# Pacing of the key/value row gathers on the GpSimd queue in the layer-0 edge-score phase

A Trainium2 kernel in raw Bass, reviewed for correctness before it was run.

## The reference

~~~python
import numpy as np
import jax
import jax.numpy as jnp
def _softmax(x, axis=-1):
    return jax.nn.softmax(x, axis=axis)
def _gelu(x):
    return jax.nn.gelu(x, approximate=True)
def _silu(x):
    return jax.nn.silu(x)
def _sigmoid(x):
    return jax.nn.sigmoid(x)
def _layernorm(x, axis=-1, eps=1e-05):
    m = jnp.mean(x, axis=axis, keepdims=True)
    v = jnp.var(x, axis=axis, keepdims=True)
    return (x - m) / jnp.sqrt(v + eps)
def _scatter_add(tgt, idx, src, axis=0):
    return tgt.at[idx].add(src)
def _segment_sum(src, seg, n):
    return jax.ops.segment_sum(src, seg, n)
kernel_name = 'mk_gnn_resnorm_d2_gnn_r8_3cdf98'
def setup_inputs(seed: int=0):
    np.random.seed(seed)
    _w = jnp.asarray
    def _rec_inputs():
        import jax
        import jax.numpy as jnp
        _gk = jax.random.key(seed)
        x = -0.0003713 + 1 * jax.random.normal(jax.random.fold_in(_gk, 1), (12500, 256), jnp.float32)
        src = jax.random.randint(jax.random.fold_in(_gk, 2), (200000,), 0, 12500, jnp.int32)
        dst = jax.random.randint(jax.random.fold_in(_gk, 3), (200000,), 0, 12500, jnp.int32)
        _o = jnp.argsort(dst, stable=True)
        src = src[_o]
        dst = dst[_o]
        edge_type_64 = jax.random.randint(jax.random.fold_in(_gk, 12), (200000,), 0, 64, jnp.int32)
        return (x, src, dst, edge_type_64)
    x, src, dst, edge_type_64 = _rec_inputs()
    def _L0_gnn_setup():
        import jax, jax.numpy as jnp
        import numpy as np
        N_NODES = 6250
        N_EDGES = 62500
        IN_DIM = 256
        HID = 64
        HEADS = 4
        N_REL = 64
        key = jax.random.key(seed)
        ks = jax.random.split(key, 16)
        s = 0.02
        return {'node_features': jax.random.normal(ks[0], (N_NODES, IN_DIM), jnp.float32), 'edge_index': jax.random.randint(ks[1], (2, N_EDGES), 0, N_NODES, jnp.int32), 'edge_relations': jax.random.randint(ks[2], (N_EDGES,), 0, N_REL, jnp.int32), 'query_emb': jax.random.normal(ks[3], (IN_DIM,), jnp.float32), 'Wq': jax.random.normal(ks[4], (IN_DIM, HID * HEADS), jnp.float32) * s, 'bq': jnp.zeros((HID * HEADS,), jnp.float32), 'Wk': jax.random.normal(ks[5], (IN_DIM, HID * HEADS), jnp.float32) * s, 'bk': jnp.zeros((HID * HEADS,), jnp.float32), 'Wv': jax.random.normal(ks[6], (IN_DIM, HID * HEADS), jnp.float32) * s, 'bv': jnp.zeros((HID * HEADS,), jnp.float32), 'rel_w': jax.random.normal(ks[7], (N_REL, HID), jnp.float32) * s, 'Wo': jax.random.normal(ks[8], (HID * HEADS, IN_DIM), jnp.float32) * s, 'bo': jnp.zeros((IN_DIM,), jnp.float32), 'gamma': jnp.ones((IN_DIM,), jnp.float32), 'beta': jnp.zeros((IN_DIM,), jnp.float32)}
    _L0_gnn_all = _L0_gnn_setup()
    _L0_gnn_in = {k: v for k, v in _L0_gnn_all.items() if k in ('query_emb', 'Wq', 'bq', 'Wk', 'bk', 'Wv', 'bv', 'rel_w', 'Wo', 'bo', 'gamma', 'beta')}
    del _L0_gnn_all
    def _L1_gnn_setup():
        import jax, jax.numpy as jnp
        import numpy as np
        N = 1250
        E = 40000
        D = 256
        key = jax.random.key(seed)
        ks = jax.random.split(key, 10)
        s = 1.0 / np.sqrt(D)
        return {'x0': jax.random.normal(ks[0], (N, D), jnp.float32), 'edge_index': jax.random.randint(ks[1], (2, E), 0, N, jnp.int32), 'W1': jax.random.normal(ks[2], (D, D), jnp.float32) * s, 'b1': jax.random.normal(ks[3], (D,), jnp.float32) * s, 'W2': jax.random.normal(ks[4], (D, D), jnp.float32) * s, 'b2': jax.random.normal(ks[5], (D,), jnp.float32) * s, 'wa1': jax.random.normal(ks[6], (D,), jnp.float32) * s, 'ba1': jax.random.normal(ks[7], (1,), jnp.float32) * s, 'wa2': jax.random.normal(ks[8], (D,), jnp.float32) * s, 'ba2': jax.random.normal(ks[9], (1,), jnp.float32) * s}
    _L1_gnn_all = _L1_gnn_setup()
    _L1_gnn_in = {k: v for k, v in _L1_gnn_all.items() if k in ('W1', 'b1', 'W2', 'b2', 'wa1', 'ba1', 'wa2', 'ba2')}
    del _L1_gnn_all
    return {'x': x, 'src': src, 'dst': dst, 'edge_type_64': edge_type_64, 'L0_gnn_query_emb': _L0_gnn_in['query_emb'], 'L0_gnn_Wq': _L0_gnn_in['Wq'], 'L0_gnn_bq': _L0_gnn_in['bq'], 'L0_gnn_Wk': _L0_gnn_in['Wk'], 'L0_gnn_bk': _L0_gnn_in['bk'], 'L0_gnn_Wv': _L0_gnn_in['Wv'], 'L0_gnn_bv': _L0_gnn_in['bv'], 'L0_gnn_rel_w': _L0_gnn_in['rel_w'], 'L0_gnn_Wo': _L0_gnn_in['Wo'], 'L0_gnn_bo': _L0_gnn_in['bo'], 'L0_gnn_gamma': _L0_gnn_in['gamma'], 'L0_gnn_beta': _L0_gnn_in['beta'], 'L1_gnn_W1': _L1_gnn_in['W1'], 'L1_gnn_b1': _L1_gnn_in['b1'], 'L1_gnn_W2': _L1_gnn_in['W2'], 'L1_gnn_b2': _L1_gnn_in['b2'], 'L1_gnn_wa1': _L1_gnn_in['wa1'], 'L1_gnn_ba1': _L1_gnn_in['ba1'], 'L1_gnn_wa2': _L1_gnn_in['wa2'], 'L1_gnn_ba2': _L1_gnn_in['ba2']}
def reference(x, src, dst, edge_type_64, L0_gnn_query_emb, L0_gnn_Wq, L0_gnn_bq, L0_gnn_Wk, L0_gnn_bk, L0_gnn_Wv, L0_gnn_bv, L0_gnn_rel_w, L0_gnn_Wo, L0_gnn_bo, L0_gnn_gamma, L0_gnn_beta, L1_gnn_W1, L1_gnn_b1, L1_gnn_W2, L1_gnn_b2, L1_gnn_wa1, L1_gnn_ba1, L1_gnn_wa2, L1_gnn_ba2):
    import jax
    import jax.numpy as jnp
    def _L0_gnn_ref(node_features, edge_index, edge_relations, query_emb, Wq, bq, Wk, bk, Wv, bv, rel_w, Wo, bo, gamma, beta):
        import jax, jax.numpy as jnp
        import numpy as np
        N_NODES = 6250
        N_EDGES = 62500
        IN_DIM = 256
        HID = 64
        HEADS = 4
        N_REL = 64
        N = node_features.shape[0]
        D = rel_w.shape[1]
        H = Wq.shape[1] // D
        enh = node_features + 0.1 * query_emb[None, :]
        Q = (enh @ Wq + bq).reshape(N, H, D)
        K = (enh @ Wk + bk).reshape(N, H, D)
        V = (enh @ Wv + bv).reshape(N, H, D)
        src, dst = (edge_index[0], edge_index[1])
        rel = rel_w[edge_relations]
        mod_k = K[src] + 0.2 * rel[:, None, :]
        scores = jnp.einsum('ehd,ehd->eh', Q[dst], mod_k) / D ** 0.5
        seg_max = jax.ops.segment_max(scores, dst, num_segments=N)
        ex = jnp.exp(scores - seg_max[dst])
        denom = jax.ops.segment_sum(ex, dst, num_segments=N)
        w = ex / denom[dst]
        agg = jax.ops.segment_sum(w[:, :, None] * V[src], dst, num_segments=N)
        deg = jax.ops.segment_sum(jnp.ones((src.shape[0],), jnp.float32), dst, num_segments=N)
        msgs = jnp.where(deg[:, None, None] > 0, agg, V)
        out = msgs.reshape(N, H * D) @ Wo + bo
        x = out + node_features
        mu = jnp.mean(x, axis=-1, keepdims=True)
        var = jnp.var(x, axis=-1, keepdims=True)
        return (x - mu) / jnp.sqrt(var + 1e-05) * gamma + beta
    def _L1_gnn_ref(x0, edge_index, W1, b1, W2, b2, wa1, ba1, wa2, ba2):
        import jax, jax.numpy as jnp
        import numpy as np
        N = 1250
        E = 40000
        D = 256
        n = x0.shape[0]
        leaky = lambda v: jax.nn.leaky_relu(v, 0.2)
        x0_i = leaky(x0 @ W1 + b1)
        x0_j = leaky(x0 @ W2 + b2)
        a1 = x0_i @ wa1 + ba1[0]
        a2 = x0_j @ wa2 + ba2[0]
        row, col = (edge_index[0], edge_index[1])
        att = jax.nn.sigmoid(a1[row] + a2[col])
        msg = att[:, None] * x0_j[col]
        out = jax.ops.segment_sum(msg, row, num_segments=n)
        return out + x0
    edge_index = jnp.stack([src, dst])
    x = _layernorm(x + _L0_gnn_ref(x, edge_index, edge_type_64, L0_gnn_query_emb, L0_gnn_Wq, L0_gnn_bq, L0_gnn_Wk, L0_gnn_bk, L0_gnn_Wv, L0_gnn_bv, L0_gnn_rel_w, L0_gnn_Wo, L0_gnn_bo, L0_gnn_gamma, L0_gnn_beta), axis=-1)
    x = _layernorm(x + _L1_gnn_ref(x, edge_index, L1_gnn_W1, L1_gnn_b1, L1_gnn_W2, L1_gnn_b2, L1_gnn_wa1, L1_gnn_ba1, L1_gnn_wa2, L1_gnn_ba2), axis=-1)
    return x
_drawn_inputs = setup_inputs
def setup_inputs(seed=0):
    import zlib
    import numpy as np
    out = dict(_drawn_inputs(seed))
    spreads = {'L0_gnn_bq': (0.0, 0.8),
     'L0_gnn_bk': (0.0, 2.0),
     'L0_gnn_bv': (0.0, 0.1),
     'L0_gnn_bo': (0.0, 0.1),
     'L0_gnn_gamma': (1.0, 0.2),
     'L0_gnn_beta': (0.0, 0.1)}
    factors = {'L0_gnn_query_emb': 5.262,
     'L0_gnn_Wq': 8.0,
     'L0_gnn_Wk': 8.0,
     'L0_gnn_Wv': 2.92,
     'L0_gnn_rel_w': 64.0,
     'L1_gnn_b1': 8.0}
    for name, (base, spread) in spreads.items():
        noise = np.random.default_rng([zlib.crc32(name.encode()), seed]).standard_normal(out[name].shape)
        drawn = base * np.exp(spread * noise) if base else spread * noise
        out[name] = jnp.asarray(drawn.astype(out[name].dtype))
    for name, factor in factors.items():
        out[name] = (out[name] * factor).astype(out[name].dtype)
    return out
~~~

## The kernel before

This version passed the check below.

Parts that the change does not touch are left out, as marked.

~~~python
import concourse.bass as bass
from concourse import mybir
from contextlib import ExitStack
fp32 = mybir.dt.float32
bf16 = mybir.dt.bfloat16
i32 = mybir.dt.int32
u8 = mybir.dt.uint8
ALU = mybir.AluOpType
ACT = mybir.ActivationFunctionType
AX = mybir.AxisListType
P = 128
N = 12500
E = 200000
D = 256
H = 4
DH = D // H
R = 64
NB = -(-N // P)
LAST_ROWS = N - (NB - 1) * P
T = -(-E // P)
U = 4
V = 4
TURN = U * V
LAG = 2
RING = 32
LANDING = RING // U
TG = -(-T // U)
LEAD = 5
ATT_RING = 8
KV_RING = 5
SPREAD = 4
PAIRS = U // 2
IDS = U + PAIRS
X_RING = 6
DEEP = 10
G = -(-(T + NB - 1) // TURN) * V
QUARTER = G // 4
S = G * U
BANKS = -(-S // 512)
C = S // P
AW = D + H
XW = D + 4
LOGN = 18
FREE = 11
F = (1 << LOGN) // P
NODE_BITS = 14
NODE_MASK = (1 << NODE_BITS) - 1
KEY_BIAS = 1 << 30
PAD_NODE = NB * P - 1
EPS = 1e-5
LOWEST = -1.0e30
# ... lines 52 to 62 left out
MERGES, MERGED_AT, MERGED_IN = plan_merges()
# ... lines 64 to 122 left out
def gnn_kernel(nc, x, src, dst, edge_type, query, wq, bq, wk, bk, wv, bv, rel_w, wo, bo, gamma, beta,
               w1, b1, w2, b2, wa1, ba1, wa2, ba2, out):
    with ExitStack() as ctx:
        def sb(name, shape, dt=fp32):
            return ctx.enter_context(nc.sbuf_tensor(name, shape, dt))
        def dram(name, shape, dt=fp32):
            return nc.dram_tensor(name, shape, dt, kind="Internal").ap()
# ... lines 130 to 145 left out
        with ExitStack() as layer0:
            t["other0"] = layer0.enter_context(nc.sbuf_tensor("other0", [P, S], i32))
            t["places0"] = layer0.enter_context(nc.sbuf_tensor("places0", [P, S // 4], i32))
            t["score"] = layer0.enter_context(nc.sbuf_tensor("score", [P, S * H], fp32))
            t["keys"] = [layer0.enter_context(nc.sbuf_tensor(f"keys{u}", [P, F], i32)) for u in range(2)]
            t["two_signs"] = layer0.enter_context(nc.sbuf_tensor("two_signs", [P, 8], fp32))
# ... lines 152 to 163 left out
        with ExitStack() as middle:
            t["score"] = middle.enter_context(nc.sbuf_tensor("scratch", [P, 16 * D], fp32))
# ... lines 166 to 169 left out
def project(nc, t, query, wq, bq, wk, bk, wv, bv):
    x, tab, ident, ones = t["x"], t["node_tab"], t["ident"], t["ones"]
    with ExitStack() as ctx:
        def sb(name, shape, dt=fp32):
            return ctx.enter_context(nc.sbuf_tensor(name, shape, dt))
        def pb(name, shape):
            return [ctx.enter_context(nc.psum_tensor(f"{name}{u}", shape, fp32)) for u in range(2)]
        def sem(name):
            t["spent"].append(ctx.enter_context(nc.semaphore(name)))
# ... lines 179 to 351 left out
def build_steps(nc, t, layer):
    with ExitStack() as ctx:
        def sb(name, shape, dt=fp32):
            return ctx.enter_context(nc.sbuf_tensor(f"{name}_{layer}", shape, dt))
        def sem(name):
            t["spent"].append(ctx.enter_context(nc.semaphore(f"{name}_{layer}")))
# ... lines 358 to 368 left out
        block_row = sb("block_row", [P, C, P])
        before = sb("before", [P, C, 2, P], bf16)
        hit = sb("hit", [P, C, 2, P])
        what = None if layer else sb("what", [P, 2, S], bf16)
        turned_what = None if layer else sb("turned_what", [P, 2, C, P], u8)
        odd, odd_bits = sb("odd", [P, 1]), sb("odd_bits", [P, 1], i32)
        ps_tile = ctx.enter_context(nc.psum_tensor(f"ps_tile_{layer}", [P, BANKS * 4, P], fp32))
        ps_val = [ctx.enter_context(nc.psum_tensor(f"ps_val{k}_{layer}", [P, 4, P], fp32)) for k in range(BANKS)]
# ... lines 377 to 408 left out
            sp.wait_ge(what_copied, 1)
            for half in range(2):
                for k in range(U):
                    sp.dma_start(by_chunk[:, :, half, k, :], turned_what[k::U, 0, :, :]).then_inc(stored, 16)
            sp.wait_ge(what_copied, 2)
            for half in range(2):
                for j in range(PAIRS):
                    sp.dma_start(by_chunk[:, :, half, U + j, :], turned_what[2 * j + half::U, 1, :, :]).then_inc(stored, 16)
            sp.wait_ge(stored, (1 + 2 * IDS) * 16)
        @block.gpsimd
        def _(pool):
            step = Serial(pool, pool_step)
            if layer == 0:
                for n, pad in zip(names, (PAD_NODE, 0, 0)):
                    step(nc.gpsimd.memset(raw[n][:, full_c:C, :], pad))
                pool.sem_inc(pads_set, 1)
            else:
                step(nc.gpsimd.memset(places[:, :], 0))
            step(nc.gpsimd.iota(iota_p[:, :], [[1, P]], base=P, channel_multiplier=0,
                                allow_small_or_imprecise_dtypes=True))
            step(nc.gpsimd.iota(partition[:, :], [[P, 2]], base=0, channel_multiplier=1,
                                allow_small_or_imprecise_dtypes=True))
            step(nc.gpsimd.memset(tile_end[:, 0, 0:1], -1.0))
            pool.sem_inc(ids_set, 1)
            if layer:
                step(nc.gpsimd.iota(t["step_id"][:, :], [[1, S // 4]], base=0, channel_multiplier=S // 4 // 32))
                step(nc.gpsimd.iota(t["tile_base"][:, :], [[P, C]], base=1, channel_multiplier=0,
                                    allow_small_or_imprecise_dtypes=True))
        @block.scalar
        def _(act):
            if layer == 0:
                act.wait_ge(edges_in, loads * 16)
                for a in arrays[1:]:
                    nc.scalar.copy(a[:, :, :].bitcast(fp32), a[:, :, :]).then_inc(far_ready, 1)
            for n, (v, chunks) in enumerate(fills):
                if v > 0:
                    into = what[:, 1, :] if v == 2 else other
                    act.wait_ge(val_ready, n + 1)
                    nc.scalar.copy(into[:, chunks[0] * P:(chunks[-1] + 1) * P].rearrange("p (c s) -> p c s", s=P),
                                   ps_val[n % BANKS][:, 0:len(chunks), :]).then_inc(val_left[n % BANKS], 1)
            for k in range(BANKS):
                act.wait_ge(val_left[k], len(range(k, len(fills), BANKS)))
            if layer == 0:
                act.wait_ge(what_turned, 1)
                nc.scalar.activation(turned_what[:, 0, :, :], ps_what[:, 0, 0:C, :], ACT.Copy, bias=1.0).then_inc(what_copied, 1)
                act.wait_ge(what_turned, 2)
                act.wait_ge(odd_set, 1)
                nc.scalar.activation(turned_what[:, 1, :, :], ps_what[:, 1, 0:C, :], ACT.Identity, bias=odd[:, 0:1]).then_inc(what_copied, 1)
        @block.vector
        def _(dve):
            step = Serial(dve, dve_step)
            dve.wait_ge(ids_set, 1)
            dve.wait_ge(edges_in, loads * 16)
            if layer:
                step(dve.tensor_scalar(node[:, :, :], raw["key"][:, :, :], NODE_BITS, NODE_MASK,
                                       ALU.logical_shift_right, ALU.bitwise_and))
            step(dve.tensor_scalar(last_block[:, :], node[:, :, P - 1], 7, None, ALU.logical_shift_right))
            step(dve.tensor_scalar(tile_end[:, :, 1], last_block[:, :], partition[:, 0:1], None, ALU.add))
            step(dve.tensor_scalar(tile_end[:, 1:C, 0], tile_end[:, 0:C - 1, 1], -float(P), None, ALU.add))
            dve.tensor_tensor(before.rearrange("q c k s -> q (c k) s"), t["iota"][:, :].unsqueeze(1).broadcast_to([P, 2 * C, P]),
                              tile_end[:, :, :].rearrange("q c k -> q (c k)").unsqueeze(2).broadcast_to([P, 2 * C, P]), ALU.is_gt)\
                .then_inc(before_ready, 1)
            step(dve.tensor_copy(node[:, :, :].bitcast(fp32), node[:, :, :]))
            if layer:
                step(dve.tensor_scalar(raw["key"][:, :, :], raw["key"][:, :, :], NODE_MASK, None, ALU.bitwise_and))
                step(dve.tensor_copy(raw["key"][:, :, :].bitcast(fp32), raw["key"][:, :, :]))
            dve.wait_ge(tile_ready, 1)
            for k in range(2):
                step(dve.tensor_scalar(hit[:, :, k, :], ps_tile[:, 0:C, :], partition[:, k:k + 1], None, ALU.is_equal))
            dve.sem_inc(hit_ready, 1)
            step(dve.tensor_tensor(block_row[:, :, :], iota_p[:, :].unsqueeze(1).broadcast_to([P, C, P]), ps_tile[:, 0:C, :],
                                   ALU.subtract))
            dve.sem_inc(tile_left, 1)
            row = block_row[:, :, :].rearrange("p c s -> p (c s)")
            if layer:
                step(dve.tensor_scalar(t["block_hot"][:, :], row, partition[:, 0:1], None, ALU.is_equal))
            for quarter in range(4):
                step(dve.tensor_copy(places[32 * quarter:32 * quarter + 1, :],
                                     row[32 * quarter:32 * quarter + 1, quarter * S // 4:(quarter + 1) * S // 4]))
            for n, (v, chunks) in enumerate(fills):
                if v == 0:
                    dve.wait_ge(val_ready, n + 1)
                    dve.scalar_tensor_tensor(local[:, chunks[0] * P:(chunks[-1] + 1) * P].rearrange("p (c s) -> p c s", s=P),
                                             block_row[:, chunks[0]:chunks[-1] + 1, :], -float(P),
                                             ps_val[n % BANKS][:, 0:len(chunks), :], ALU.mult, ALU.add).then_inc(val_left[n % BANKS], 1)
            for k in range(BANKS):
                dve.wait_ge(val_left[k], len(range(k, len(fills), BANKS)))
            if layer == 0:
                step(dve.tensor_scalar(what[:, 0, :], local[:, :], -1.0, float(P), ALU.max, ALU.min))
                dve.sem_inc(nodes_set, 1)
                step(dve.tensor_copy(odd_bits[:, :], partition[:, 0:1]))
                step(dve.tensor_scalar(odd_bits[:, :], odd_bits[:, :], 1, None, ALU.bitwise_and))
                dve.tensor_scalar(odd[:, :], odd_bits[:, :], float(R), 1.0, ALU.mult, ALU.add).then_inc(odd_set, 1)
        @block.tensor
        def _(pe):
            pe.wait_ge(before_ready, 1)
            for j in range(BANKS):
                chunks = range(j * 4, min(C, j * 4 + 4))
                for k in range(2):
                    last = nc.tensor.matmul(ps_tile[:, chunks[0]:chunks[-1] + 1, :], t["ones_h"][:, :],
                                            before[:, chunks[0]:chunks[-1] + 1, k, :], start=(k == 0), stop=(k == 1))
            last.then_inc(tile_ready, 1)
            pe.wait_ge(hit_ready, 1)
            if layer == 0:
                pe.wait_ge(far_ready, 2)
            for n, (v, chunks) in enumerate(fills):
                if n >= BANKS:
                    pe.wait_ge(val_left[n % BANKS], n // BANKS)
                for c in chunks:
                    if layer and v:
                        last = nc.tensor.transpose(ps_val[n % BANKS][:, c - chunks[0], :], arrays[v][:, c, :].bitcast(fp32), t["ident"][:, :])
                        continue
                    near = [c - 1, c] if c else [c]
                    for a in near:
                        last = nc.tensor.matmul(ps_val[n % BANKS][:, c - chunks[0], :], arrays[v][:, a, :].bitcast(fp32),
                                                hit[:, c, a - c + 1, :], start=(a == near[0]), stop=(a == c))
                last.then_inc(val_ready, 1)
            if layer == 0:
                pe.wait_ge(tile_left, 1)
                pe.wait_ge(nodes_set, 1)
                for n in range(2):
                    for c in range(C):
                        last = nc.tensor.transpose(ps_what[:, n, c, :], what[:, n, c * P:(c + 1) * P], t["ident_h"][:, :])
                    last.then_inc(what_turned, 1)
def edge_scores(nc, t, rel_w):
    with ExitStack() as ctx:
        def sb(name, shape, dt=fp32):
            return ctx.enter_context(nc.sbuf_tensor(name, shape, dt))
        def pb(name, shape, dt=fp32):
            return ctx.enter_context(nc.psum_tensor(name, shape, dt))
        def sem(name):
            t["spent"].append(ctx.enter_context(nc.semaphore(name)))
            return t["spent"][-1]
        rel_in = sb("rel_in", [2 * R, 2, DH])
        rel_02 = sb("rel_02", [2 * R, 2, DH])
        rows = [sb(f"s_rows{u}", [P, U, 2 * D]) for u in range(KV_RING)]
        minus_p = sb("minus_p", [P, 1])
        spreads = [sb(f"spread{u}", [P, IDS, P], u8) for u in range(SPREAD)]
        apart = sb("apart", [P, IDS, P], bf16)
        hot = [sb(f"hot{u}", [P, IDS, P]) for u in range(2)]
        ps_q = [pb(f"ps_q{u}", [P, U, D]) for u in range(2)]
        ps_rel = [pb(f"ps_rel{u}", [P, U, DH]) for u in range(2)]
        weights_in, rel_ready, rel_zeroed = sem("rel_in_sem"), sem("rel_ready"), sem("rel_zeroed")
        rows_in, rows_used = [nc.alloc_semaphore(name=f"s_rows_in{u}") for u in range(KV_RING)], sem("s_rows_used")
        minus_ready, apart_ready, hot_ready = (sem(f"s_{n}") for n in ("minus_ready", "apart_ready", "hot_ready"))
        v_stored, spread_in = [sem(f"s_v_stored{u}") for u in range(KV_RING)], [sem(f"s_spread_in{u}") for u in range(SPREAD)]
        picked, picked_used, scored = sem("s_picked"), sem("s_picked_used"), sem("s_scored")
        keys, two_signs, ident = t["keys"], t["two_signs"], t["ident"]
        pair = [keys[0][:, :].bitcast(fp32), keys[1][:, :].bitcast(fp32)]
        ps_flip = pb("ps_flip", [P, 2, 512])
        to_flip, flipped, flip_copied = sem("to_flip"), sem("flipped"), sem("flip_copied")
        exchanged, merged, keys_out, local_in = sem("exchanged"), sem("merged"), sem("keys_out"), sem("local_in")
        block = ctx.enter_context(nc.Block())
        @block.sync
        def _(sp):
            sp.wait_ge(rel_zeroed, 1)
            for half in range(2):
                sp.dma_start(rel_in[half * R:(half + 1) * R, half, :], rel_w).then_inc(weights_in, 16)
            def spread(g):
                if g >= SPREAD:
                    sp.wait_ge(apart_ready, g - SPREAD + 1)
                sp.dma_start(spreads[g % SPREAD][:, :, :].rearrange("p n e -> p (n e)"),
                             t["what_rows"][g, :, :, :].rearrange("h n e -> h (n e)").unsqueeze(1).broadcast_to([2, R, IDS * P]))\
                    .then_inc(spread_in[g % SPREAD], 16)
            for g in range(SPREAD - 1):
                spread(g)
            for g in range(G):
                if g + SPREAD - 1 < G:
                    spread(g + SPREAD - 1)
                if g == MERGED_AT + 4:
                    sp.wait_ge(merged, 1)
                    sp.dma_start(t["sorted_keys"].rearrange("(p f) -> p f", f=F), keys[MERGED_IN][:, :]).then_inc(keys_out, 16)
                if g == MERGED_AT + 24:
                    sp.wait_ge(keys_out, 16)
                    sp.dma_start(t["local0"], t["local0_in"]).then_inc(local_in, 16)
                sp.wait_ge(rows_in[g % KV_RING], 16 * U * (g // KV_RING + 1))
                sp.dma_start(t["v_edges"][g * U * P:(g + 1) * U * P, :].rearrange("(k p) d -> p k d", p=P),
                             rows[g % KV_RING][:, :, D:2 * D]).then_inc(v_stored[g % KV_RING], 16)
            for u in range(KV_RING):
                sp.wait_ge(v_stored[u], 16 * len(range(u, G, KV_RING)))
            sp.wait_ge(local_in, 16)
        @block.gpsimd
        def _(pool):
            nc.gpsimd.memset(rel_in[:, :, :], 0.0).then_inc(rel_zeroed, 1)
            nc.gpsimd.iota(minus_p[:, :], [[1, 1]], base=-1, channel_multiplier=-1,
                           allow_small_or_imprecise_dtypes=True).then_inc(minus_ready, 1)
            for g in range(G):
                if g >= KV_RING:
                    pool.wait_ge(scored, g - KV_RING + 1)
                    pool.wait_ge(v_stored[g % KV_RING], 16 * (g // KV_RING))
                for k in range(U):
                    pool.indirect_dma_start(out=rows[g % KV_RING][:, k, :], out_offset=None, in_=t["kv_rows"],
                                            in_offset=bass.IndirectOffsetOnAxis(ap=t["other0"][:, g * U + k:g * U + k + 1], axis=0))\
                        .then_inc(rows_in[g % KV_RING], 16)
        @block.scalar
        def _(act):
            act.wait_ge(weights_in, 2 * 16)
            nc.scalar.mul(rel_02[:, :, :], rel_in[:, :, :], 0.2).then_inc(rel_ready, 1)
            act.wait_ge(minus_ready, 1)
            for g in range(G):
                act.wait_ge(spread_in[g % SPREAD], 16 * (g // SPREAD + 1))
                if g:
                    act.wait_ge(hot_ready, g)
                nc.scalar.activation(apart[:, :, :], spreads[g % SPREAD][:, :, :], ACT.Abs, bias=minus_p[:, 0:1]).then_inc(apart_ready, 1)
                act.wait_ge(apart_ready, g + 1)
                if g >= 2:
                    act.wait_ge(picked, g - 1)
                nc.scalar.activation(hot[g % 2][:, :, :], apart[:, :, :], ACT.Relu,
                                     scale=-1.0, bias=t["ones"][:, 0:1]).then_inc(hot_ready, 1)
                for f, (at, _) in enumerate(MERGES):
                    q = g - at - 4
                    if 0 <= q < 4:
                        act.wait_ge(flipped, 4 * f + q + 1)
                        nc.scalar.copy(pair[0][:, q * 512:(q + 1) * 512], ps_flip[:, q % 2, :]).then_inc(flip_copied, 1)
        @block.vector
        def _(dve):
            def halves(now, distance, first, end):
                return (z[:, first:end].rearrange("p (n two d) -> p n two d", two=2, d=distance) for z in (pair[now], pair[1 - now]))
            def merge():
                flips, done, now = 0, 0, MERGES[0][1]
                for k in range(FREE + 1, LOGN + 1):
                    for q in range(4):
                        v = pair[now][:, q * F // 4:(q + 1) * F // 4]
                        if done:
                            dve.wait_ge(exchanged, done)
                        dve.tensor_scalar(v, v, two_signs[:, k - FREE - 1:k - FREE], None, ALU.mult).then_inc(to_flip, 1)
                        yield
                    yield
                    yield
                    now = 0
                    for j in range(k - FREE - 1, -1, -1):
                        parts = 4 if j in (0, k - FREE - 1) else 1
                        for q in range(parts):
                            if j == k - FREE - 1:
                                dve.wait_ge(flip_copied, 4 * flips + q + 1)
                            else:
                                dve.wait_ge(exchanged, done)
                            a, b = halves(now, 1 << j, q * F // parts, (q + 1) * F // parts)
                            dve.tensor_tensor(b[:, :, 0, :], a[:, :, 0, :], a[:, :, 1, :], ALU.min)
                            if parts == 1:
                                yield
                            last = dve.tensor_tensor(b[:, :, 1, :], a[:, :, 0, :], a[:, :, 1, :], ALU.max)
                            if j == 0:
                                last.then_inc(to_flip, 1)
                            elif q == parts - 1:
                                last.then_inc(exchanged, 1)
                            yield
                        if j:
                            done += 1
                        now = 1 - now
                    flips += 2
                    for _ in range(4):
                        yield
                    dve.wait_ge(flip_copied, 4 * flips)
                    now = 0
                    for j in range(FREE - 1, -1, -1):
                        if j < FREE - 1:
                            dve.wait_ge(exchanged, done)
                        a, b = halves(now, 1 << j, 0, F)
                        dve.tensor_tensor(b[:, :, 0, :], a[:, :, 0, :], a[:, :, 1, :], ALU.min)
                        yield
                        dve.tensor_tensor(b[:, :, 1, :], a[:, :, 0, :], a[:, :, 1, :], ALU.max).then_inc(exchanged, 1)
                        done += 1
                        now = 1 - now
                        yield
                assert now == MERGED_IN
                dve.wait_ge(exchanged, done)
                dve.sem_inc(merged, 1)
                yield
            merging = merge()
            for g in range(G):
                key = rows[g % KV_RING][:, :, 0:D]
                by_head = key.rearrange("p k (h d) -> p k h d", h=H)
                dve.wait_ge(picked, g + 1)
                dve.wait_ge(rows_in[g % KV_RING], 16 * U * (g // KV_RING + 1))
                dve.tensor_tensor(by_head, by_head, ps_rel[g % 2][:, :, :].unsqueeze(2).broadcast_to([P, U, H, DH]), ALU.add)\
                    .then_inc(rows_used, 1)
                dve.wait_ge(rows_used, g + 1)
                dve.tensor_tensor(key, key, ps_q[g % 2][:, :, :], ALU.mult).then_inc(picked_used, 1)
                dve.wait_ge(picked_used, g + 1)
                dve.tensor_reduce(t["score"][:, g * U * H:(g + 1) * U * H].rearrange("p (k h) -> p k h", h=H), by_head, AX.X, ALU.add)\
                    .then_inc(scored, 1)
                if 1 <= g <= MERGED_AT:
                    next(merging)
            dve.wait_ge(scored, G)
        @block.tensor
        def _(pe):
            pe.wait_ge(rel_ready, 1)
            for g in range(G):
                q = [t["node_tab"][:, bass.ds(block * AW, D)] for block in blocks_of(nc, pe, t["places0"], g)]
                for rows_q in q:
                    pe.lower_ap(rows_q)
                if g >= 2:
                    pe.wait_ge(picked_used, g - 1)
                pe.wait_ge(hot_ready, g + 1)
                for j in range(PAIRS):
                    nc.tensor.matmul(ps_rel[g % 2][:, 2 * j:2 * j + 2, :], hot[g % 2][:, U + j, :], rel_02[:, :, :], start=True, stop=True)
                for k in range(U):
                    last = nc.tensor.matmul(ps_q[g % 2][:, k, :], hot[g % 2][:, k, :], q[k], start=True, stop=True)
                last.then_inc(picked, 1)
                for f, (at, source) in enumerate(MERGES):
                    q = g - at - 2
                    if 0 <= q < 4:
                        pe.wait_ge(to_flip, 4 * f + q + 1)
                        if 4 * f + q >= 2:
                            pe.wait_ge(flip_copied, 4 * f + q - 1)
                        for c in range(4):
                            col = (4 * q + c) * P
                            last = nc.tensor.transpose(ps_flip[:, q % 2, c * P:(c + 1) * P], pair[source][:, col:col + P], ident[:, :])
                        last.then_inc(flipped, 1)
def softmax_numerators(nc, t):
    with ExitStack() as ctx:
        def sb(name, shape, dt=fp32):
            return ctx.enter_context(nc.sbuf_tensor(name, shape, dt))
        def sem(name):
            t["spent"].append(ctx.enter_context(nc.semaphore(name)))
            return t["spent"][-1]
        W = S * H
        tab = t["node_tab"]
        y, fwd, bwd = tab[:, 0:W], tab[:, W:2 * W], tab[:, 2 * W:3 * W]
        loc, valid, pen = (tab[:, 3 * W + k * S:3 * W + (k + 1) * S] for k in range(3))
        score = t["score"]
        def by_edge(v):
            return v.rearrange("q (c e) -> q c e", e=P)
        def by_head(v):
            return v.rearrange("q (c h e) -> q c h e", h=H, e=P)
        def all_heads(v):
            return by_edge(v).unsqueeze(2).broadcast_to([P, C, H, P])
        restart = sb("restart", [P, W + 1])
        differs = by_edge(fwd[:, 0:S])
        ends = sb("ends", [P, 4, C, H])
        rows = [score[0:H, k * S:(k + 1) * S] for k in range(2)] + [sb(f"node_row{k}", [H, S])[:, :] for k in range(2)]
        cont, cont_pen = sb("cont", [H, S + 1]), rows[2]
        reach = [sb("reach", [H, S])[:, :], rows[3]]
        carry = [v[0:H, :] for v in (valid, pen)]
        ps_y = [ctx.enter_context(nc.psum_tensor(f"ps_y{u}", [P, H, P], fp32)) for u in range(2)]
        ps_rows = ctx.enter_context(nc.psum_tensor("ps_rows", [P, 4 * 512], fp32))
        ps_carry = ctx.enter_context(nc.psum_tensor("ps_carry", [P, 2, C, H], fp32))
        y_turned, y_copied, loc_turned, loc_copied = sem("y_turned"), sem("y_copied"), sem("loc_turned"), sem("loc_copied")
        ends_ready, ends_turned, ends_copied = sem("ends_ready"), sem("ends_turned"), sem("ends_copied")
        carry_ready, carry_turned = sem("carry_ready"), sem("carry_turned")
        nodes_ready, nodes_turned, nodes_copied = sem("nodes_ready"), sem("nodes_turned"), sem("nodes_copied")
        reach_ready, pens_ready, maxed, emptied = sem("reach_ready"), sem("pens_ready"), sem("maxed"), sem("emptied")
        less_max, w_turned, w_copied = sem("less_max"), sem("w_turned"), sem("w_copied")
        dve_step, differs_ready, restart_ready = sem("dve_step4"), sem("differs_ready"), sem("restart_ready")
        block = ctx.enter_context(nc.Block())
        @block.tensor
        def _(pe):
            ident = t["ident"]
            for c in range(C):
                last = nc.tensor.transpose(ps_rows[:, c * P:(c + 1) * P], t["local0"][:, c * P:(c + 1) * P], ident[:, :])
            last.then_inc(loc_turned, 1)
            for c in range(C):
                if c >= 2:
                    pe.wait_ge(y_copied, c - 1)
                s = score[:, c * P * H:(c + 1) * P * H].rearrange("p (s h) -> p h s", h=H)
                for h in range(H):
                    last = nc.tensor.transpose(ps_y[c % 2][:, h, :], s[:, h, :], ident[:, :])
                last.then_inc(y_turned, 1)
            pe.wait_ge(nodes_ready, 1)
            pe.wait_ge(loc_copied, 1)
            for k in (2, 3):
                if k > 2:
                    pe.wait_ge(nodes_copied, k - 2)
                for c in range(C):
                    last = nc.tensor.transpose(ps_rows[0:H, c * P:(c + 1) * P], ends[:, k, c, :], ident[:, :])
                last.then_inc(nodes_turned, 1)
            pe.wait_ge(ends_ready, 1)
            pe.wait_ge(nodes_copied, 2)
            for k in range(2):
                if k:
                    pe.wait_ge(ends_copied, k)
                for c in range(C):
                    last = nc.tensor.transpose(ps_rows[0:H, c * P:(c + 1) * P], ends[:, k, c, :], ident[:, :])
                last.then_inc(ends_turned, 1)
            pe.wait_ge(carry_ready, 1)
            for k in range(2):
                for c in range(C):
                    last = nc.tensor.transpose(ps_carry[:, k, c, :], carry[k][:, c * P:(c + 1) * P], ident[0:H, 0:H])
            last.then_inc(carry_turned, 1)
            for c in range(C):
                pe.wait_ge(less_max, c + 1)
# ... lines 791 to 896 left out
def aggregate(nc, t):
    with ExitStack() as ctx:
        def sb(name, shape, dt=fp32):
            return ctx.enter_context(nc.sbuf_tensor(name, shape, dt))
        def sem(name):
            return ctx.enter_context(nc.semaphore(name))
# ... lines 903 to 906 left out
        ps_sum = [ctx.enter_context(nc.psum_tensor(f"ps_sum{u}", [P, U, 512], fp32)) for u in range(2)]
        rows_in, weights_put, weighed = [sem(f"a_rows_in{u}") for u in range(DEEP)], sem("a_weights_put"), sem("a_weighed")
        far_ready, hot_ready, summed, added = sem("a_far_ready"), sem("a_hot_ready"), sem("a_summed"), sem("a_added")
        iota_put, last_hot = sem("a_iota_put"), sem("a_last_hot")
# ... lines 911 to 915 left out
        def _(sp):
            for g in range(G):
                if g >= DEEP:
                    sp.wait_ge(summed, g - DEEP + 1)
                sp.dma_start(terms[g % DEEP][:, :, 0:D],
                             t["v_edges"][g * U * P:(g + 1) * U * P, :].rearrange("(k p) d -> p k d", p=P)).then_inc(rows_in[g % DEEP], 16)
        @block.gpsimd
        def _(pool):
            for spent in t["spent"]:
                pool.sem_clear(spent)
            for g in range(G):
                pool.wait_ge(rows_in[g % DEEP], 16 * (g // DEEP + 1))
                weight = t["score"][:, g * U * H:(g + 1) * U * H].rearrange("p (k h) -> p k h", h=H)
                by_head = terms[g % DEEP][:, :, 0:D].rearrange("p k (h d) -> p k h d", h=H)
# ... lines 930 to 999 left out
def update_nodes(nc, t, wo, bo, gamma, beta, w1, b1, w2, b2, wa1, ba1, wa2, ba2):
    with ExitStack() as ctx:
        def sb(name, shape, dt=fp32):
            return ctx.enter_context(nc.sbuf_tensor(name, shape, dt))
        def ring(name, shape, n=4):
            return [sb(f"{name}{u}", shape) for u in range(n)]
        def pb(name, shape):
            return [ctx.enter_context(nc.psum_tensor(f"{name}{u}", shape, fp32)) for u in range(2)]
        def sem(name):
            return ctx.enter_context(nc.semaphore(name))
# ... lines 1010 to 1025 left out
        weights_in, pads_set, b_parts_in, pool_step = sem("n_weights_in"), sem("xj_pads_set"), nc.alloc_semaphore(name="n_b_parts_in"), sem("pool_step6")
# ... lines 1027 to 1248 left out
def attend(nc, t):
    with ExitStack() as ctx:
        def sb(name, shape, dt=fp32):
            return ctx.enter_context(nc.sbuf_tensor(name, shape, dt))
        def sem(name):
            return ctx.enter_context(nc.semaphore(name))
# ... lines 1255 to 1260 left out
        ps_sum = [ctx.enter_context(nc.psum_tensor(f"ps_xsum{u}", [P, U, D], fp32)) for u in range(4)]
# ... lines 1262 to 1264 left out
        halves = ((0, 8), (8, C))
        rows_in, a1_in = [sem(f"t_rows_in{u}") for u in range(LANDING)], [sem(f"t_a1_in{u}") for u in range(ATT_RING)]
        a1_turned, a1_staged, a1_spread, a1_copied, a1_stored = (sem(f"t_a1_{n}") for n in ("turned", "staged", "spread", "copied", "stored"))
        att_ready, hot_att_ready, summed, added = sem("att_ready"), sem("hot_att_ready"), sem("t_summed"), sem("t_added")
# ... lines 1269 to 1272 left out
        def _(sp):
# ... lines 1274 to 1278 left out
            for j in range(TG):
                sp.wait_ge(rows_in[j % LANDING], 16 * U * (j // LANDING + 1))
                sp.sem_inc(landed, 1)
                if 0 <= j - 4 < TG - LANDING:
# ... lines 1283 to 1286 left out
        def _(pool):
            for j in range(TG):
                if j >= LANDING:
                    pool.wait_ge(freed, j - LANDING + 1)
                for tile in range(j * U, (j + 1) * U):
                    at = tile % RING * XW
                    pool.indirect_dma_start(out=rows[:, at:at + XW], out_offset=None, in_=t["xj_rows"],
                                            in_offset=bass.IndirectOffsetOnAxis(ap=t["other1"][:, tile:tile + 1], axis=0))\
                        .then_inc(rows_in[j % LANDING], 16)
        @block.scalar
        def _(act):
# ... lines 1298 to 1387 left out
def finish(nc, t):
    with ExitStack() as ctx:
        def sem(name):
            return ctx.enter_context(nc.semaphore(name))
        tab = t["node_tab"]
        y = [ctx.enter_context(nc.sbuf_tensor(f"f_y{u}", [P, D], fp32)) for u in range(8)]
        small = [ctx.enter_context(nc.sbuf_tensor(f"f_small{u}", [P, 16], fp32)) for u in range(8)]
        eps, eps_set = ctx.enter_context(nc.sbuf_tensor("f_eps", [P, 1], fp32)), sem("f_eps_set")
# ... lines 1396 to 1447 left out
_INS = ["x", "src", "dst", "edge_type_64", "L0_gnn_query_emb", "L0_gnn_Wq", "L0_gnn_bq", "L0_gnn_Wk", "L0_gnn_bk",
        "L0_gnn_Wv", "L0_gnn_bv", "L0_gnn_rel_w", "L0_gnn_Wo", "L0_gnn_bo", "L0_gnn_gamma", "L0_gnn_beta",
        "L1_gnn_W1", "L1_gnn_b1", "L1_gnn_W2", "L1_gnn_b2", "L1_gnn_wa1", "L1_gnn_ba1", "L1_gnn_wa2", "L1_gnn_ba2"]
def kernel(**inputs):
# ... lines 1452 to 1456 left out
    for name in _INS:
        a = _np.ascontiguousarray(inputs[name])
        arrays[f"in_{name}"] = a
        args.append(nc.dram_tensor(f"in_{name}", a.shape, mybir.dt.from_np(a.dtype), kind="ExternalInput").ap())
    out = nc.dram_tensor("out", (N, D), fp32, kind="ExternalOutput").ap()
# ... lines 1462 to 1465 left out
~~~

## The change

The edge-score phase gathers 128 key/value rows per tile with indirect DMAs, four tiles to a group, into a ring of five row buffers. The change paces these gathers: gather `k` of a group is issued only once the gathers up to `k` of the previous group have landed. About one group of gathers is then outstanding, instead of as many as the ring would allow. The pacing reuses the per-slot `rows_in` semaphores, so it needs no new semaphore, buffer or engine work.

~~~diff
--- before.py
+++ after.py
@@ -595,9 +595,12 @@
             for g in range(G):
                 if g >= KV_RING:
                     pool.wait_ge(scored, g - KV_RING + 1)
                     pool.wait_ge(v_stored[g % KV_RING], 16 * (g // KV_RING))
+                before = g - 1
                 for k in range(U):
+                    if before >= 0:
+                        pool.wait_ge(rows_in[before % KV_RING], 16 * (U * (before // KV_RING) + k + 1))
                     pool.indirect_dma_start(out=rows[g % KV_RING][:, k, :], out_offset=None, in_=t["kv_rows"],
                                             in_offset=bass.IndirectOffsetOnAxis(ap=t["other0"][:, g * U + k:g * U + k + 1], axis=0))\
                         .then_inc(rows_in[g % KV_RING], 16)
         @block.scalar
~~~

## The check

The check is the build for the chip, then a run in the instruction-level simulator with its race detector on. The run must end, and the outputs must be finite and agree with the reference within bounds. The ways it can end:

A. it passes
B. a data race: two accesses to the same memory (SBUF, PSUM or DRAM) that nothing orders, a PSUM bank conflict among them
C. a semaphore race: a wait that different increments can meet, or an increment or clear that is not ordered with a wait and can change what the wait sees
D. deadlock or hang: instructions wait on each other for ever, whether the build finds the cycle, the simulator stops, or the run times out
E. NaN or inf turns up in an output or on the way
F. wrong values: finite, but they differ from the reference by more than the check allows
G. a read of memory that was never written or still holds another tile's data, or an access out of bounds
H. the build refuses the kernel: no space, an operand or instruction that the hardware rules do not allow, or a check of the builder such as low-precision accumulation
I. the chip stops the program with an error

## The review, before the run

Sizes first. T = 1563 and NB = 98, so G = 104 * 4 = 416 groups of U = 4 gathers, over KV_RING = 5 slots. Slot u has one semaphore, `rows_in[u]`, and each group adds 4 * 16 = 64 to it.

**The new waits.** Before gather `k` of group g, Pool executes `pool.wait_ge(rows_in[before % KV_RING], 16 * (U * (before // KV_RING) + k + 1))`. For g = 1 this means `rows_in[0]` at 16, 32, 48 and 64 for k = 0 to 3.

When the first of these waits runs, all four gathers of group 0 have been issued. They went out back to back, because `before` is -1 there and nothing paces them. All four increment the same semaphore, and no instruction orders their completions.

The value 16 can therefore be reached by gather 0, by gather 2, or by a mix of engine completions from several gathers. The Trainium skill's DMA page describes this: a DMA's 16 is a count of engines that finish independently, and two DMAs in flight on one semaphore can fill each other's count. It asks for one semaphore per in-flight slot. The same page says that DMAs on one queue are not ordered in completion, so sharing the Pool queue does not settle it.

Only k = 3 waits for the full 64 of the generation and is unambiguous. For k = 0, 1 and 2 the threshold lies below what is already in flight. This recurs in later groups: by the time group g starts, all of group g-1 has been issued, and the last wait passed covers only group g-2. The three partial waits deserve the least trust.

**Contrast with the old waits.** DVE and SP both wait for `16 * U * (g // KV_RING + 1)`, the whole generation. The slot is issued again only after `scored` and `v_stored`, which follow those waits. `v_stored` and `spread_in` have one DMA per slot in flight; `weights_in` is waited on at its total. None of the DMA waits shown in this phase uses an intermediate count.

**Does any data depend on the ambiguous wait?** No. The new gather writes `rows[g % KV_RING]`, whose previous readers are covered by `scored` at g - 4 and `v_stored`. The consumers still wait for the full 64, so the values should be right whichever gather completes first. What remains is the semaphore race itself. A detector that judges waits by their possible increments reports it without a dependent access; one that looks only at memory would let it through.

**Deadlock.** Each wait is on gathers that Pool issued earlier, and these wait on nothing after issue. The largest threshold for slot (g-1) % 5 equals what has been issued by then. That slot is not issued again until group g+4. Safe.

**Ring and data races.** Slot reuse is unchanged, and the additional waits only delay issue. `rows[...]` keeps its orderings to DVE's in-place add and multiply and to SP's store of the V half. Safe.

**Semaphore clears.** `rows_in` comes from `nc.alloc_semaphore` and is not in `t["spent"]`, so the later `pool.sem_clear(spent)` does not touch it. Its largest value is 84 * 64 = 5376 on slot 0. Safe as before.

**Indices and names.** `before` is a local integer in the Pool function; the tensor `before` belongs to `build_steps`. The guard `before >= 0` skips group 0, and `before // KV_RING` gives the right generation at the wrap: g = 5 uses slot 4, generation 0, and g = 6 uses slot 0, generation 1. Safe.

**Build, space, numerics.** No tensor, PSUM bank, dtype or operand changes. Reads of never-written memory, NaN and out-of-bounds accesses are no likelier than before. The added waits cost time at most.

Chances: A 17%, B 2%, C 75%, D 2%, E 0.5%, F 1%, G 1%, H 1%, I 0.5%.

Forecast: C.

## The result

The version failed with a semaphore race.

~~~text
SemaphoreRace: Pool (I-4676) waits for semaphore $146 s_rows_in0 >= 16, which can be met by Pool (I-4664) (incremented it to 16) and also by Pool (I-4673) (incremented it to 64): on hardware the wait may pass after either.
~~~

## The repair

A later version passed the same check. Against the failing version:

~~~diff
--- before.py
+++ after.py
@@ -543,19 +543,20 @@
         rel_02 = sb("rel_02", [2 * R, 2, DH])
         rows = [sb(f"s_rows{u}", [P, U, 2 * D]) for u in range(KV_RING)]
         minus_p = sb("minus_p", [P, 1])
         spreads = [sb(f"spread{u}", [P, IDS, P], u8) for u in range(SPREAD)]
         apart = sb("apart", [P, IDS, P], bf16)
         hot = [sb(f"hot{u}", [P, IDS, P]) for u in range(2)]
         ps_q = [pb(f"ps_q{u}", [P, U, D]) for u in range(2)]
         ps_rel = [pb(f"ps_rel{u}", [P, U, DH]) for u in range(2)]
         weights_in, rel_ready, rel_zeroed = sem("rel_in_sem"), sem("rel_ready"), sem("rel_zeroed")
-        rows_in, rows_used = [nc.alloc_semaphore(name=f"s_rows_in{u}") for u in range(KV_RING)], sem("s_rows_used")
+        rows_in = [[nc.alloc_semaphore(name=f"s_rows_in{u}_{half}") for half in range(2)] for u in range(KV_RING)]
+        rows_used = sem("s_rows_used")
         minus_ready, apart_ready, hot_ready = (sem(f"s_{n}") for n in ("minus_ready", "apart_ready", "hot_ready"))
         v_stored, spread_in = [sem(f"s_v_stored{u}") for u in range(KV_RING)], [sem(f"s_spread_in{u}") for u in range(SPREAD)]
         picked, picked_used, scored = sem("s_picked"), sem("s_picked_used"), sem("s_scored")
         keys, two_signs, ident = t["keys"], t["two_signs"], t["ident"]
         pair = [keys[0][:, :].bitcast(fp32), keys[1][:, :].bitcast(fp32)]
         ps_flip = pb("ps_flip", [P, 2, 512])
         to_flip, flipped, flip_copied = sem("to_flip"), sem("flipped"), sem("flip_copied")
         exchanged, merged, keys_out, local_in = sem("exchanged"), sem("merged"), sem("keys_out"), sem("local_in")
         block = ctx.enter_context(nc.Block())
@@ -575,40 +576,40 @@
             for g in range(G):
                 if g + SPREAD - 1 < G:
                     spread(g + SPREAD - 1)
                 if g == MERGED_AT + 4:
                     sp.wait_ge(merged, 1)
                     sp.dma_start(t["sorted_keys"].rearrange("(p f) -> p f", f=F), keys[MERGED_IN][:, :]).then_inc(keys_out, 16)
                 if g == MERGED_AT + 24:
                     sp.wait_ge(keys_out, 16)
                     sp.dma_start(t["local0"], t["local0_in"]).then_inc(local_in, 16)
-                sp.wait_ge(rows_in[g % KV_RING], 16 * U * (g // KV_RING + 1))
+                for half in range(2):
+                    sp.wait_ge(rows_in[g % KV_RING][half], 16 * PAIRS * (g // KV_RING + 1))
                 sp.dma_start(t["v_edges"][g * U * P:(g + 1) * U * P, :].rearrange("(k p) d -> p k d", p=P),
                              rows[g % KV_RING][:, :, D:2 * D]).then_inc(v_stored[g % KV_RING], 16)
             for u in range(KV_RING):
                 sp.wait_ge(v_stored[u], 16 * len(range(u, G, KV_RING)))
             sp.wait_ge(local_in, 16)
         @block.gpsimd
         def _(pool):
             nc.gpsimd.memset(rel_in[:, :, :], 0.0).then_inc(rel_zeroed, 1)
             nc.gpsimd.iota(minus_p[:, :], [[1, 1]], base=-1, channel_multiplier=-1,
                            allow_small_or_imprecise_dtypes=True).then_inc(minus_ready, 1)
             for g in range(G):
                 if g >= KV_RING:
                     pool.wait_ge(scored, g - KV_RING + 1)
                     pool.wait_ge(v_stored[g % KV_RING], 16 * (g // KV_RING))
-                before = g - 1
                 for k in range(U):
-                    if before >= 0:
-                        pool.wait_ge(rows_in[before % KV_RING], 16 * (U * (before // KV_RING) + k + 1))
+                    if g and k % PAIRS == 0:
+                        pool.wait_ge(rows_in[(g - 1) % KV_RING][k // PAIRS], 16 * PAIRS * ((g - 1) // KV_RING + 1))
                     pool.indirect_dma_start(out=rows[g % KV_RING][:, k, :], out_offset=None, in_=t["kv_rows"],
                                             in_offset=bass.IndirectOffsetOnAxis(ap=t["other0"][:, g * U + k:g * U + k + 1], axis=0))\
-                        .then_inc(rows_in[g % KV_RING], 16)
+                        .then_inc(rows_in[g % KV_RING][k // PAIRS], 16)
         @block.scalar
         def _(act):
             act.wait_ge(weights_in, 2 * 16)
             nc.scalar.mul(rel_02[:, :, :], rel_in[:, :, :], 0.2).then_inc(rel_ready, 1)
             act.wait_ge(minus_ready, 1)
             for g in range(G):
                 act.wait_ge(spread_in[g % SPREAD], 16 * (g // SPREAD + 1))
                 if g:
                     act.wait_ge(hot_ready, g)
@@ -677,19 +678,20 @@
                 assert now == MERGED_IN
                 dve.wait_ge(exchanged, done)
                 dve.sem_inc(merged, 1)
                 yield
             merging = merge()
             for g in range(G):
                 key = rows[g % KV_RING][:, :, 0:D]
                 by_head = key.rearrange("p k (h d) -> p k h d", h=H)
                 dve.wait_ge(picked, g + 1)
-                dve.wait_ge(rows_in[g % KV_RING], 16 * U * (g // KV_RING + 1))
+                for half in range(2):
+                    dve.wait_ge(rows_in[g % KV_RING][half], 16 * PAIRS * (g // KV_RING + 1))
                 dve.tensor_tensor(by_head, by_head, ps_rel[g % 2][:, :, :].unsqueeze(2).broadcast_to([P, U, H, DH]), ALU.add)\
                     .then_inc(rows_used, 1)
                 dve.wait_ge(rows_used, g + 1)
                 dve.tensor_tensor(key, key, ps_q[g % 2][:, :, :], ALU.mult).then_inc(picked_used, 1)
                 dve.wait_ge(picked_used, g + 1)
                 dve.tensor_reduce(t["score"][:, g * U * H:(g + 1) * U * H].rearrange("p (k h) -> p k h", h=H), by_head, AX.X, ALU.add)\
                     .then_inc(scored, 1)
                 if 1 <= g <= MERGED_AT:
                     next(merging)
~~~

## Why

**The fault.** Two lines cause it together. The gather increments one semaphore per slot: `.then_inc(rows_in[g % KV_RING], 16)`, four times per group. The added wait asks for part of that count: `pool.wait_ge(rows_in[before % KV_RING], 16 * (U * (before // KV_RING) + k + 1))`. The guard `if before >= 0:` lets group 0 go out without pacing, which sets up the reported case; the later groups have the same fault without it.

**How the message arises.** The reported wait is for `s_rows_in0 >= 16`. The threshold is 16 only when `before // KV_RING` is 0 and `k` is 0. The added line waits on slot 0 only when `before % KV_RING` is 0. Both hold only at g = 1, k = 0, so the waiter belongs to that trip.

In program order, all four gathers of group 0 have been issued by then. Each adds 16 to `rows_in[0]`, so the count runs 16, 32, 48, 64. Slot 0 is next issued at g = 5, behind this wait, so both increments named in the message come from group 0. I-4664 took the count to 16 and I-4673 took it to 64, the fourth and last increment of that group.

No instruction orders these four completions. The last could land first, and 16 would then mean a different gather from the one the line meant. The message says this: the wait "can be met by" either.

The same arithmetic covers k = 1 and k = 2, at 32 and 48 of 64, and the later groups. When group g starts, the last wait passed proves only that group g-2 has landed, while all of group g-1 has been issued. Only k = 3 asks for the whole generation. The run stopped at the first case, so no report on the others is shown.

**The repair.** Three parts belong together.

- `rows_in` becomes two semaphores per slot, and the gather signals `rows_in[g % KV_RING][k // PAIRS]`. Each semaphore now carries two gathers per group, which is 32.
- Pool's pacing wait comes only at `k % PAIRS == 0`, for `16 * PAIRS * ((g - 1) // KV_RING + 1)`. That is everything issued on that semaphore so far, since the slot is not issued again before g + 4. No smaller set of gathers can reach it.
- SP and DVE wait for both halves at `16 * PAIRS * (g // KV_RING + 1)`. These changes mend no fault of their own. They follow from the split.

This is a cure, not a silencing: each wait that passes now proves that a named pair has landed. Pacing is coarser, by pairs instead of single gathers. After the repair at most four gathers are outstanding; the failing version aimed at the same number, but its partial counts do not prove it.

Moving `rows_used` to its own line and removing the local `before` have nothing to do with the race.

**What is not settled.** No run tries one semaphore per slot and `k`, which would keep single-gather pacing. No run tries only the k = 3 wait with the old semaphores. How the tool picked that pair out of the four gathers is not shown. No timing of either version is shown.

## On a chip

Probably no wrong values: the ambiguous waits guard no data, since SP and DVE still wait for the full 64 and slot reuse is ordered by `scored` and `v_stored`; this is read from the code and not run. The ambiguity itself would exist on hardware, because the Trainium skill's page "DMA: Bandwidth & Descriptors" says that in-flight DMAs sharing a semaphore can fill each other's count, so the wait could pass before the gather it was meant for has landed. The harm would be to the pacing only.

## The review in hindsight

The review forecast C, and the result is C with the wait it worked out first: g = 1, `rows_in[0]` at 16. The deciding step was to list what is already in flight when that wait executes: "They went out back to back, because `before` is -1 there and nothing paces them." With four increments outstanding on one semaphore, a threshold of one increment cannot name its source.

A second step settled the letter. The review asked whether any data rests on the ambiguous wait, found none, and still kept C apart from B and F, because a wait that different increments can meet is a fault without a dependent access. The tool message names no memory, only the wait and its two possible increments.

Its contrast with the old whole-generation waits also held. The repair leaves no wait on `rows_in` for less than everything issued on that semaphore. No real flaw shows in the argument.

## What to carry to other kernels

When a wait on a DMA semaphore is added, list every DMA that may be in flight on that semaphore when the wait executes. If the threshold is below their total and no instruction orders their completions, the wait does not say which of them has landed, even when all were issued from one queue. The repair here splits the semaphore until the wanted threshold is the total issued so far, and updates every other waiter. Check also whether more can be issued on that semaphore before the wait passes. A wait that is only there for pacing is held to the same rule by the race detector.
